# A change to a kernel

A Trainium2 kernel in raw Bass. Each change is traced through the code before it is run; then its result is given, and at the end why.

## The inputs

The reference program's inputs, by name, type and shape:

~~~text
x: float32 [8, 256, 256]
ctx_1024: float32 [8, 77, 256]
L0_xattn_sa_wq: float32 [256, 256]
L0_xattn_sa_bq: float32 [256]
L0_xattn_sa_wk: float32 [256, 256]
L0_xattn_sa_bk: float32 [256]
L0_xattn_sa_wv: float32 [256, 256]
L0_xattn_sa_bv: float32 [256]
L0_xattn_sa_wo: float32 [256, 256]
L0_xattn_sa_bo: float32 [256]
L0_xattn_ca_wq: float32 [256, 256]
L0_xattn_ca_bq: float32 [256]
L0_xattn_ca_wk: float32 [256, 256]
L0_xattn_ca_bk: float32 [256]
L0_xattn_ca_wv: float32 [256, 256]
L0_xattn_ca_bv: float32 [256]
L0_xattn_ca_wo: float32 [256, 256]
L0_xattn_ca_bo: float32 [256]
L0_xattn_ln1_g: float32 [256]
L0_xattn_ln1_b: float32 [256]
L0_xattn_ln2_g: float32 [256]
L0_xattn_ln2_b: float32 [256]
L0_xattn_ln3_g: float32 [256]
L0_xattn_ln3_b: float32 [256]
L0_xattn_router_w: float32 [256, 8]
L0_xattn_router_b: float32 [8]
L0_xattn_e_w1: float32 [8, 256, 1024]
L0_xattn_e_b1: float32 [8, 1024]
L0_xattn_e_w2: float32 [8, 1024, 256]
L0_xattn_e_b2: float32 [8, 256]
~~~

## The kernel

This version passes the check below. Parts that the changes do not touch are left out, as marked.

~~~python
from contextlib import ExitStack
import concourse.bass as bass
from concourse import mybir
ALU = mybir.AluOpType
ACT = mybir.ActivationFunctionType
AX = mybir.AxisListType.X
F32 = mybir.dt.float32
BF16 = mybir.dt.bfloat16
I32 = mybir.dt.int32
U32 = mybir.dt.uint32
P = 128
B, S, D = 8, 256, 256
H = 16
HD = D // H
SE = 77
E, FF, TOPK = 8, 1024, 2
T = B * S
QT_N = S // P
DC = D // P
FC = FF // P
HC = H // DC
STRIPS = 4
EPS = 1e-5
MASKED = -1e30
ROW = D + 2
REGION = T + P
NBLK = T * TOPK // P + E - 1
NDUMMY = NBLK - T * TOPK // P
XS_ROWS = E * REGION + NDUMMY * P
Y_PAD = T * TOPK
Y_ROWS = Y_PAD + (E + NDUMMY) * P
UA, UB = 12, 8
UNITS = UA + UB
SB = 3
TB = 3
LAG = 4
# ... lines 37 to 42 stand in the diff
def b_unit(m):
    q, c, par = m // 4, m // 2 % 2, m % 2
    return c, q, range(4 * par, 4 * par + 4), SE
def head_of(c, slot):
    return c * HC + 2 * (slot % STRIPS) + slot // STRIPS
class WorkUse:
    def __init__(self, n, at, had):
        self.bank, self.filled, self.had = n % 2, at(n + 1), had
class Unit:
    def __init__(self, what, n, pos, at, at_half, freed, after):
        self.kind, self.b, self.m = what
        self.bank, self.turn = pos % SB, n % 2
        self.done, self.turn_done, self.freed, self.after = at(n + 1), at_half(n // 2 + 1), freed, after
# ... lines 56 to 80 left out
def batch_script(loop):
# ... lines 82 to 84 left out
    def numbered(steps, i, bank_step, unit_step):
# ... lines 86 to 90 left out
        for name, what in steps:
            if name == "scores":
                kind, b, m = what
# ... lines 94 to 130 left out
    last = [(name, what) for name, what in turn_steps(*batches(TURN1 - 1)) if name not in no_bank | {"scores", "turn", "values"}][-2:]
# ... lines 132 to 136 left out
class Chain:
    def __init__(self, eng, sem, per, turns):
        self.eng, self.sem, self.per, self.turns, self.n, self.i = eng, sem, per, turns, 0, None
    def enter(self, i):
        self.i, self.before = i, self.n
    def leave(self):
        assert self.n - self.before == self.per, ("links in the loop", self.n - self.before)
        self.n, self.i = self.before + self.per * self.turns, None
    def link(self, ins):
        self.n += 1
        ins.then_inc(self.sem, 1)
        self.eng.wait_ge(self.sem, self.n if self.i is None else self.n + self.per * self.i)
def decoder_layer(nc, t, out):
    ctx = ExitStack()
    with ctx:
        def sb(name, shape, dt=F32):
            return ctx.enter_context(nc.sbuf_tensor(name, shape, dt))
        def sem(name):
# ... lines 155 to 161 stand in the diff
        SHARED = 5120
        shared = sb("shared", [P, SHARED])
        at = [0]
        def part(n):
            at[0] += n
            assert at[0] <= SHARED, at[0]
            return shared[:, at[0] - n:at[0]]
        wA = {k: part(DC * D).rearrange("p (k n) -> p k n", k=DC) for k in ("wq", "wk", "wv", "wo")}
        x_in = part(QT_N * D).rearrange("p (t d) -> p t d", t=QT_N)
        xres = part(QT_N * D).rearrange("p (t d) -> p t d", t=QT_N)
        qT = part(DC * S).rearrange("p (c n) -> p c n", c=DC)
        kT = part(DC * S).rearrange("p (c n) -> p c n", c=DC)
        vz = part(QT_N * H * 32).rearrange("p (t n) -> p t n", t=QT_N)
        at[0] = 0
        xb = [part(ROW) for _ in range(RING)]
        b2b = [part(D) for _ in range(RING)]
# ... lines 178 to 183 stand in the diff
        wB = {k: sb(f"{k}_cross", [P, DC, D]) for k in ("wq", "wk", "wv", "wo")}
        vecs = {k: sb(k, [P, D]) for k in ("bvA", "boA", "bvB", "boB", "g1", "be1", "g2", "be2", "g3", "be3")}
        rw = sb("router_w", [P, DC, E])
        rb = sb("router_b", [P, E])
        bias_rows, b1_rows = w2[0:4 * DC, E - 1, 0, 0:P], w2[0:E * FC, E - 1, 1, 0:P]
        bias = sb("bias", [P, 4 * DC])
        b1 = sb("b1", [P, E * FC])
        xT = sb("xT", [P, DC, S])
        q2T = sb("q2T", [P, DC, S])
        x1 = sb("x1", [P, QT_N, D])
        x1res = sb("x1res", [P, QT_N, D])
        ctx_in = sb("ctx_in", [SE, D])
# ... lines 196 to 202 left out
        sums = {k: sb(f"sums{k}", [P, QT_N, H]) for k in "AB"}
        rinv = {k: sb(f"rinv{k}", [P, QT_N, H]) for k in "AB"}
# ... lines 205 to 207 left out
        rows = sb("rows", [P, TOPK, QT_N, ROW])
        y_b = rows[:, 1, :, 0:D]
        stats = {k: sb(f"stats{k}", [P, QT_N, 6]) for k in "AB"}
        mv = {k: sb(f"mv{k}", [P, QT_N, 2]) for k in "AB"}
        var = {k: sb(f"var{k}", [P, QT_N]) for k in "AB"}
        rstd = {k: sb(f"rstd{k}", [P, QT_N]) for k in "AB"}
# ... lines 214 to 227 left out
        run = sb("run", [P, E])
        run1 = sb("run1", [P, E])
        base = sb("base", [P, E])
        place = sb("place", [P, QT_N, E])
        picked = sb("picked", [P, E])
        slotf = sb("slotf", [P, TOPK, QT_N])
        slot = sb("slot", [P, TOPK, QT_N], U32)
        idf = sb("idf", [P, TOPK, QT_N])
# ... lines 236 to 238 left out
        before = sb("before", [P, P], BF16)
        onesb = sb("onesb", [P, P], BF16)
        hmask = sb("hmask", [P, HC])
# ... lines 242 to 249 stand in the diff
        ones8 = sb("ones8", [P, E])
        cum = sb("cum", [P, E])
        blk_row = sb("blk_row", [P, NBLK], I32)
        blk_e = sb("blk_e", [P, NBLK], I32)
        pad_row = sb("pad_row", [P, E], I32)
        bank = [ctx.enter_context(nc.psum_tensor(f"bank{k}", [P, 512], F32)) for k in range(8)]
        s_bank, t_bank, w_bank, o_bank = bank[0:SB], bank[SB:5], bank[5:7], bank[7]
        consts_dve = sem("consts_dve")
        consts_pool = sem("consts_pool")
        pool_own = sem("pool_own")
        pool_late = sem("pool_late")
        dve_own = sem("dve_own")
# ... lines 262 to 268 stand in the diff
        x_loaded, ctx_loaded = sem("x_loaded"), sem("ctx_loaded")
        work_filled = sem("work_filled")
        xT_ready, xres_ready = sem("xT_ready"), sem("xres_ready")
        q_ready, kT_ready, kz_ready, vz_ready = sem("q_ready"), sem("kT_ready"), sem("kz_ready"), sem("vz_ready")
        cT_ready, k2T_ready, k2z_ready, v2z_ready = sem("cT_ready"), sem("k2T_ready"), sem("k2z_ready"), sem("v2z_ready")
# ... lines 274 to 278 left out
        rinv_ready, rT_ready, rexp_ready, oT_ready = ({k: sem(f"{n}{k}") for k in "AB"} for n in
                                                      ("rinv_ready", "rT_ready", "rexp_ready", "oT_ready"))
# ... lines 281 to 287 stand in the diff
        logits_ready, places_ready = sem("logits_ready"), sem("places_ready")
# ... lines 289 to 307 stand in the diff
            taken.update({"rT" + k: rT_ready[k], "R" + k: rexp_ready[k], "wo" + k: sum_ready[k]})
# ... lines 309 to 314 stand in the diff
                sp.dma_start(x_in, t["x"][bass.ds(b, 1), :, :].rearrange("a (t p) d -> p (a t) d", p=P)).then_inc(x_loaded, 16)
# ... lines 316 to 344 stand in the diff
                load_x(b)
            def next_ctx(b):
# ... lines 347 to 377 stand in the diff
                e = sp.value_load(blk_e[0:1, bass.ds(j, 1)], min_val=0, max_val=E - 1)
                sp.dma_start(xb[slot_], xs_dram[bass.ds(r, P), :]).then_inc(blk_loaded[slot_], 16)
                sp.dma_start(b2b[slot_], t["e_b2"][bass.ds(e, 1), :].to_broadcast([P, D])).then_inc(blk_loaded[slot_], 16)
            for j in range(RING):
                load_block(j, j)
            with sp.Fori(0, (NBLK - RING) // RING) as i:
                for s in range(RING):
                    sp.wait_ge(y_written[s], 16 * i + 16)
                    load_block(i * RING + RING + s, s)
            for j in range(NBLK // RING * RING, NBLK):
                sp.wait_ge(y_written[j % RING], 16 * (j // RING))
# ... lines 389 to 414 stand in the diff
                if w.had is not None:
                    name, b = w.had
                    pe.wait_ge(taken[name], b + 1)
                return w_bank[w.bank]
            def turn4(w, src):
                o = open_bank(w)
                for c in range(DC):
                    for tt in range(QT_N):
                        last = nc.tensor.transpose(o[:, c * S + tt * P:c * S + tt * P + P], src[:, tt, c * P:c * P + P], ident[:, :])
                last.then_inc(work_filled, 1)
            def across(w, wt, src, n):
                o = open_bank(w)
                for c in range(DC):
                    for k in range(DC):
                        last = nc.tensor.matmul(o[:, c * n:c * n + n], wt[:, k, c * P:c * P + P], src[:, k, :], start=k == 0, stop=k == DC - 1)
                last.then_inc(work_filled, 1)
            def along(w, wt, src):
                o = open_bank(w)
                for tt in range(QT_N):
                    for k in range(DC):
                        last = nc.tensor.matmul(o[:, tt * D:tt * D + D], src[:, k, tt * P:tt * P + P], wt[:, k, :], start=k == 0, stop=k == DC - 1)
                last.then_inc(work_filled, 1)
            def scores(u):
                if u.freed is not None:
                    pe.wait_ge(probs_ready, u.freed)
                o = s_bank[u.bank]
                if u.kind == "A":
# ... lines 442 to 448 stand in the diff
                    nc.tensor.matmul(o3[:, :, keys - P:keys], identb[:, :], causal[:, None, :].to_broadcast([P, n, P]),
                                     start=False, stop=True).then_inc(scores_ready, 1)
                else:
# ... lines 452 to 458 stand in the diff
                pe.wait_ge(probs_ready, u.done)
                if u.turn_freed is not None:
                    pe.wait_ge(probsT_ready[u.turn], u.turn_freed)
                o, p = t_bank[u.turn], probs[u.bank]
                for j in range(4):
                    if u.kind == "A":
# ... lines 465 to 468 left out
            def values(u):
                pe.wait_ge(probsT_ready[u.turn], u.turn_done)
                p = probsT[u.bank]
                if u.m == 0:
                    pe.wait_ge(vz_ready if u.kind == "A" else v2z_ready, u.b + 1)
                    if u.after is not None:
                        pe.wait_ge(oT_ready[u.after[0]], u.after[1] + 1)
# ... lines 476 to 503 left out
            pe.wait_ge(consts_pool, 1)
            pe.wait_ge(consts_dve, 1)
            pe.wait_ge(rows_loaded, 16 * 5)
            nc.tensor.transpose(t_bank[0][:, 0:4 * DC], bias_rows, ident[0:4 * DC, 0:4 * DC])
            nc.tensor.transpose(t_bank[1][:, 0:E * FC], b1_rows, ident[0:E * FC, 0:E * FC]).then_inc(bias_turned, 1)
            scope = ExitStack()
            for name, what, w in batch_script(lambda: scope.enter_context(pe.Fori(0, NL))):
                if name == "leave":
                    scope.close()
                elif name == "xT":
                    pe.wait_ge(x_loaded, what * 16 + 16)
# ... lines 515 to 524 stand in the diff
                    if isinstance(what, int) and what == 0:
                        pe.wait_ge(wB_loaded, 16 * 5)
# ... lines 527 to 530 left out
                elif name == "k2":
                    pe.wait_ge(cT_ready, what + 1)
                    across(w, wB["wk"], cT, SE)
# ... lines 534 to 536 left out
                        last = nc.tensor.matmul(o[0:SE, 0:D], cT[:, k, :], wB["wv"][:, k, :], start=k == 0, stop=k == DC - 1)
# ... lines 538 to 544 left out
                elif name == "x2T":
                    pe.wait_ge(x2_ready, what + 1)
# ... lines 547 to 564 left out
                elif name in ("woA", "woB"):
                    pe.wait_ge(oT_ready[name[-1]], what + 1)
# ... lines 567 to 573 left out
            h_bank, g_bank, x_bank, y_bank = bank[0:2], bank[2:4], bank[4], bank[6:8]
            def block_T(j, s):
                pe.wait_ge(blk_loaded[s], 32 * (j // RING) + 32 if isinstance(j, int) else j[1] * 32 + j[2] // RING * 32 + 32)
# ... lines 577 to 607 left out
            def down(j, e):
                n = j if isinstance(j, int) else j[2]
                pe.wait_ge(gelu_ready, jval(j, 1))
                if n > 1:
                    pe.wait_ge(y_ready, jval(j, -1))
# ... lines 613 to 624 left out
            pe.wait_ge(experts_loaded, 16 * (2 * E - 3))
# ... lines 626 to 631 left out
            turns = (NBLK - 2) // RING
            with pe.Fori(0, turns) as i:
                for s in range(RING):
                    step(("loop", i, s + 1), ("loop", i, s), ("loop", i, s + 2))
            for j in range(turns * RING + 1, NBLK):
                step(j, j - 1, j + 1 if j + 1 < NBLK else None)
            turn_h(NBLK - 1)
# ... lines 639 to 648 stand in the diff
            act.wait_ge(bias_ready, 1)
            def shifted(w, dst, n, col):
                act.wait_ge(work_filled, w.filled)
                for c in range(DC):
                    last = nc.scalar.activation(dst[:, c, :], w_bank[w.bank][:, c * n:c * n + n], ACT.Identity, bias=bias[:, col + c:col + c + 1])
# ... lines 654 to 656 left out
            for name, what, w in batch_script(lambda: scope.enter_context(act.Fori(0, NL))):
# ... lines 658 to 660 left out
                elif name in ("xT", "x1T", "x2T"):
                    ready = {"xT": xT_ready, "x1T": x1T_ready, "x2T": x2T_ready}[name]
                    act.wait_ge(work_filled, w.filled)
                    ins = nc.scalar.copy(flat(xT), w_bank[w.bank][:, :])
# ... lines 665 to 671 stand in the diff
                    act.wait_ge(work_filled, w.filled)
                    ins = nc.scalar.copy(flat(cT), w_bank[w.bank][:, 0:DC * SE])
# ... lines 674 to 680 stand in the diff
                    act.wait_ge(work_filled, w.filled)
                    ins = nc.scalar.copy(rT[:, :], w_bank[w.bank][0:H, 0:S])
# ... lines 683 to 687 left out
                elif name == "scores":
# ... lines 689 to 691 left out
                    c, q, heads, keys = a_unit(u.m) if u.kind == "A" else b_unit(u.m)
# ... lines 693 to 697 left out
                elif name == "turn":
                    u = what
                    if turns_on(u.kind, u.m) == "act":
                        act.wait_ge(turned, u.done)
                        n = P if u.kind == "A" else SE
                        nc.scalar.copy(probsT[u.bank][0:n, :], t_bank[u.turn][0:n, :]).then_inc(probsT_ready[u.turn], 1)
                elif name == "route":
                    act.wait_ge(rmax_ready, b + 1)
                    for tt in range(QT_N):
                        last = nc.scalar.activation(etop[:, tt, :], top[:, tt, :], ACT.Exp, bias=ntop[:, tt:tt + 1], accum_out=esum[:, tt:tt + 1])
                    last.then_inc(rexps_ready, 1)
# ... lines 709 to 714 stand in the diff
            def take_x(j):
                act.wait_ge(xbT_filled, jv(j, 1))
                nc.scalar.copy(xbT.rearrange("p c n -> p (c n)"), x_bank[:, 0:D]).then_inc(xbT_ready, 1)
            def gelu(j):
                e = act.value_load(blk_e[0:1, bass.ds(jv(j, 0), 1)], min_val=0, max_val=E - 1)
                act.wait_ge(hT_filled, jv(j, 1))
                for f in range(FC):
                    last = nc.scalar.activation(gT[:, f, :], g_bank[f // 4][:, f % 4 * P:f % 4 * P + P], ACT.Gelu, bias=b1[:, bass.ds(e * FC + f, 1)])
# ... lines 723 to 736 left out
        def _(pool):
            own = Chain(pool, pool_own, POOL_LINKS, NL)
            gp = nc.gpsimd
# ... lines 740 to 744 left out
            own.link(gp.affine_select(out=causal[:, :], in_=causal[:, :], compare_op=ALU.is_ge, fill=MASKED, base=0, pattern=[[-1, P]], channel_multiplier=1))
            own.link(gp.memset(before[:, :], 1.0))
            own.link(gp.affine_select(out=before[:, :], in_=before[:, :], compare_op=ALU.is_gt, fill=0.0, base=0, pattern=[[1, P]], channel_multiplier=-1))
            hm = hmask[:, :].rearrange("p (a s) -> p a s", a=2)
            own.link(gp.memset(hmask[:, :], 1.0))
            own.link(gp.affine_select(out=hm, in_=hm, compare_op=ALU.is_ge, fill=0.0, base=0, pattern=[[-HD, 2], [-2 * HD, STRIPS]], channel_multiplier=1))
            own.link(gp.affine_select(out=hm, in_=hm, compare_op=ALU.is_ge, fill=0.0, base=HD - 1, pattern=[[HD, 2], [2 * HD, STRIPS]], channel_multiplier=-1))
            own.link(gp.memset(spread[:, :, :], 1.0))
            own.link(gp.affine_select(out=spread[:, :, :], in_=spread[:, :, :], compare_op=ALU.is_ge, fill=0.0, base=0, pattern=[[P, DC], [1, P]], channel_multiplier=-HD))
            own.link(gp.affine_select(out=spread[:, :, :], in_=spread[:, :, :], compare_op=ALU.is_ge, fill=0.0, base=HD - 1, pattern=[[-P, DC], [-1, P]], channel_multiplier=HD))
            own.link(gp.iota(iota8[:, :], pattern=[[1, E]], base=0, channel_multiplier=0, allow_small_or_imprecise_dtypes=True))
            own.link(gp.iota(base[:, :], pattern=[[REGION, E]], base=0, channel_multiplier=0, allow_small_or_imprecise_dtypes=True))
# ... lines 757 to 767 stand in the diff
                own.enter(i)
                return i
            for name, what, w in batch_script(loop):
                b = what
                first = isinstance(b, int) and b == 0
                if name == "leave":
# ... lines 774 to 779 stand in the diff
                    gp.tensor_tensor(xres, x_in, two(vecs["boA"]), ALU.add).then_inc(xres_ready, 1)
                elif name in ("k", "k2"):
# ... lines 782 to 795 stand in the diff
                    pool.wait_ge(x1_ready, b + 1)
                    if not first:
                        pool.wait_ge(sum_ready["B"], b)
                    gp.tensor_tensor(x1res[:, :, :], x1[:, :, :], two(vecs["boB"]), ALU.add).then_inc(x1res_ready, 1)
                elif name == "zB":
                    pool.wait_ge(z_ready["B"], b + 1)
# ... lines 802 to 811 stand in the diff
                    pool.sem_inc(held["pool"], 1)
                    for k in range(TOPK):
                        for tt in range(QT_N):
                            gp.indirect_dma_start(out=xs_dram, out_offset=bass.IndirectOffsetOnAxis(ap=slot[:, k, tt:tt + 1], axis=0),
                                                  in_=rows[:, k, tt, :], in_offset=None).then_inc(dispatched, 16)
            def put(j):
                n = j if isinstance(j, int) else j[2]
                s = n % RING
                pool.wait_ge(y_ready, j + 1 if isinstance(j, int) else j[1] * RING + (j[2] + 1))
                pool.sem_inc(held["pool"], 1)
                gp.indirect_dma_start(out=y_dram, out_offset=bass.IndirectOffsetOnAxis(ap=xb[s][:, D:D + 1].bitcast(U32), axis=0),
                                      in_=xb[s][:, 0:D], in_offset=None).then_inc(y_written[s], 16)
            turns = NBLK // RING
            with pool.Fori(0, turns) as i:
                for s in range(RING):
# ... lines 827 to 843 stand in the diff
            v = nc.vector
            own = Chain(dve, dve_own, DVE_LINKS, NL)
            v.memset(onesb[:, :], 1.0)
            v.memset(half[:, :], -0.5)
            v.memset(ones8[:, :], 1.0)
            v.memset(vz, 0.0)
# ... lines 850 to 856 stand in the diff
                dve.wait_ge(resem, b + 1)
                if k == "B" and not first:
                    dve.wait_ge(dispatched, b * (16 * QT_N * TOPK))
                ins = v.tensor_tensor(y, w_bank[w.bank][:, :].rearrange("p (t d) -> p t d", t=QT_N), res, ALU.add)
                ins.then_inc(sum_ready[k], 1)
                dve.wait_ge(sum_ready[k], b + 1)
                for tt in range(QT_N):
                    ins = v.bn_stats(stats[k][:, tt, :], y[:, tt, :])
                own.link(ins)
                dve.sem_inc(held["dve"], 1)
                for tt in range(QT_N):
                    ins = v.bn_aggr(mv[k][:, tt, :], stats[k][:, tt, :])
                own.link(ins)
                v.tensor_scalar(var[k][:, :], mv[k][:, :, 1], EPS, None, ALU.add).then_inc(var_ready[k], 1)
# ... lines 871 to 888 left out
            def loop():
                i = scope.enter_context(dve.Fori(0, NL))
                own.enter(i)
                return i
            for name, what, w in batch_script(loop):
                b = what
                first = isinstance(b, int) and b == 0
# ... lines 896 to 899 left out
                    scaled_q(w, qT, 0, q_ready)
                elif name == "q2":
# ... lines 902 to 912 stand in the diff
                    u = what
                    dve.wait_ge(scores_ready, u.done)
                    c, q, heads, keys = a_unit(u.m) if u.kind == "A" else b_unit(u.m)
                    n = len(heads)
                    v.tensor_reduce(nmax[u.bank][:, 0:n], s_bank[u.bank][:, 0:n * keys].rearrange("p (h k) -> p h k", h=n), AX, ALU.max, negate=True).then_inc(max_ready, 1)
                elif name == "turn":
                    u = what
                    if turns_on(u.kind, u.m) == "dve":
                        dve.wait_ge(turned, u.done)
                        n = P if u.kind == "A" else SE
# ... lines 923 to 929 left out
                elif name in ("oTA", "oTB"):
# ... lines 931 to 933 left out
                    v.tensor_tensor(oT[:, :, :].rearrange("p c n -> p (c n)"), o_bank[:, :], rexp[:, :, :].rearrange("p c n -> p (c n)"), ALU.mult).then_inc(oT_ready[k], 1)
# ... lines 935 to 942 left out
                elif name == "route":
# ... lines 944 to 951 left out
                    v.tensor_scalar(ntop[:, :], top[:, :, 0], -1.0, None, ALU.mult).then_inc(rmax_ready, 1)
# ... lines 953 to 960 left out
                    v.tensor_tensor(member[:, :, :], hot[0][:, :, :], hot[1][:, :, :], ALU.add).then_inc(member_ready, 1)
# ... lines 962 to 971 left out
                elif name == "rank":
                    dve.wait_ge(work_filled, w.filled)
                    o = w_bank[w.bank]
                    own.link(v.tensor_tensor(run1[:, :], run[:, :], o[:, 2 * E:3 * E], ALU.add))
                    v.tensor_tensor(place[:, 0, :], o[:, 0:E], run[:, :], ALU.add)
                    own.link(v.tensor_tensor(place[:, 1, :], o[:, E:2 * E], run1[:, :], ALU.add))
                    v.tensor_tensor(run[:, :], run1[:, :], o[:, 3 * E:4 * E], ALU.add).then_inc(places_ready, 1)
                    for k in range(TOPK):
                        for tt in range(QT_N):
                            own.link(v.tensor_tensor(picked[:, :], hot[k][:, tt, :], place[:, tt, :], ALU.mult))
                            own.link(v.tensor_reduce(slotf[:, k, tt:tt + 1], picked[:, :], AX, ALU.add))
                    if not first:
                        dve.wait_ge(dispatched, b * (16 * QT_N * TOPK))
                    v.tensor_copy(slot[:, :, :], slotf[:, :, :])
# ... lines 986 to 992 stand in the diff
            own.link(v.tensor_single_scalar(nbi[:, :], nbi[:, :], P.bit_length() - 1, ALU.arith_shift_right))
            own.link(v.tensor_copy(nb[:, :], nbi[:, :]))
            own.link(v.tensor_tensor_scan(cum[:, :], ones8[:, :], nb[:, :], 0.0, ALU.mult, ALU.add))
            wide = lambda x: x[:, None, :].to_broadcast([P, NBLK, E])
            own.link(v.tensor_tensor(ge, jgrid[:, :, None].to_broadcast([P, NBLK, E]), wide(cum), ALU.is_ge))
            own.link(v.tensor_reduce(blkf, ge, AX, ALU.add))
            own.link(v.tensor_tensor(ge, ge, wide(nb), ALU.mult))
            own.link(v.tensor_reduce(skipped, ge, AX, ALU.add))
            own.link(v.tensor_tensor(skipped, jgrid[:, :], skipped, ALU.subtract))
            own.link(v.tensor_scalar(skipped, skipped, float(P), None, ALU.mult))
# ... lines 1003 to 1009 stand in the diff
                n = j if isinstance(j, int) else j[2]
                for h in range(2):
                    dve.wait_ge(h_filled, 2 * jv(j, 0) + h + 1)
                    if n > 0 and h == 0:
                        dve.wait_ge(hT_filled, jv(j, 0))
                    v.tensor_copy(hid[:, h * 512:h * 512 + 512], h_bank[h][:, :]).then_inc(h_ready, 1)
            def take_y(j):
# ... lines 1017 to 1024 stand in the diff
                moe.enter(i)
                for s in range(RING):
                    take_h(("loop", i, s + 1))
                    take_y(("loop", i, s))
                moe.leave()
            for j in range(turns * RING + 1, NBLK):
# ... lines 1031 to 1059 stand in the diff
_SHORT = {"ctx": "ctx_1024", "x": "x"}
_LAYER = ["sa_wq", "sa_bq", "sa_wk", "sa_bk", "sa_wv", "sa_bv", "sa_wo", "sa_bo", "ca_wq", "ca_bq", "ca_wk", "ca_bk", "ca_wv", "ca_bv",
          "ca_wo", "ca_bo", "ln1_g", "ln1_b", "ln2_g", "ln2_b", "ln3_g", "ln3_b", "router_w", "router_b", "e_w1", "e_b1", "e_w2", "e_b2"]
# ... lines 1063 to 1077 left out
~~~

## The check

Each version is built for the chip and then run in the instruction-level simulator with its race detector on. The run must end, and the outputs must be finite and agree with the reference within bounds. A version can fail by a data race, a semaphore race, a deadlock, NaN or inf, wrong values, a read of memory that it has not written, or a refusal by the build. The simulator fills memory that was never written with NaN and refuses most reads of bytes that still belong to an earlier tile.

## Change 1, to the kernel above

~~~diff
--- before.py
+++ after.py
@@ -37,6 +37,7 @@
 TURN0, TURN1 = 1, B - 2
 NL = TURN1 - TURN0
 RING = 4
+TAIL = 4
 def a_unit(m):
     c, r = divmod(m, 6)
     return (c, 0, range(4 * r, 4 * r + 4), P) if r < 2 else (c, 1, range(2 * r - 4, 2 * r - 2), S)
@@ -155,7 +156,6 @@
             return ctx.enter_context(nc.semaphore(name))
         xs_dram = nc.dram_tensor("dispatched", (XS_ROWS, ROW), F32, kind="Internal").ap()
         y_dram = nc.dram_tensor("expert_rows", (Y_ROWS, D), F32, kind="Internal").ap()
-        x2_dram = nc.dram_tensor("x2_rows", (T, D), F32, kind="Internal").ap()
         w1 = sb("w1", [P, DC, E, FF])
         w2 = sb("w2", [P, E, FC, D])
         kz = w2[:, E - 2:E, :, :]
@@ -178,6 +178,8 @@
         xbT = part(DC * P).rearrange("p (c n) -> p c n", c=DC)
         hid = part(FF)
         gT = part(FF).rearrange("p (f n) -> p f n", f=FC)
+        pad_rows = shared[:, at[0] - 2 * FF - DC * P:at[0] - 2 * FF - DC * P + E * ROW].rearrange("p (e d) -> p e d", e=E)
+        y_sum = part(D)
         ge = part(NBLK * E).rearrange("p (j e) -> p j e", j=NBLK)
         skipped, blkf = part(NBLK), part(NBLK)
         y_a = xres
@@ -242,8 +244,7 @@
         spread = sb("spread", [H, DC, P])
         iota8 = sb("iota8", [P, E])
         half = sb("half", [P, QT_N])
-        padmeta = sb("padmeta", [P, E + NDUMMY, 2])
-        filler = vecs["boA"]
+        dummy_meta = sb("dummy_meta", [P, NDUMMY, 2])
         jgrid = sb("jgrid", [P, NBLK])
         nb = sb("nb", [P, E])
         nbi = sb("nbi", [P, E], I32)
@@ -262,7 +263,8 @@
         dve_moe = sem("dve_moe")
         dve_tail = sem("dve_tail")
         act_own = sem("act_own")
-        wA_loaded, wB_loaded, vec_loaded = sem("wA_loaded"), sem("wB_loaded"), sem("vec_loaded")
+        wqk_loaded, wvo_loaded, wB_loaded = sem("wqk_loaded"), sem("wvo_loaded"), sem("wB_loaded")
+        vecA_loaded, vec_loaded = sem("vecA_loaded"), sem("vec_loaded")
         rows_loaded = sem("rows_loaded")
         bias_turned, bias_ready = sem("bias_turned"), sem("bias_ready")
         experts_loaded, late_loaded = sem("experts_loaded"), sem("late_loaded")
@@ -281,7 +283,6 @@
         var_ready, rstd_ready, z_ready = ({k: sem(f"{n}{k}") for k in "AB"} for n in
                                           ("var_ready", "rstd_ready", "z_ready"))
         x1_ready, x1res_ready, x2_ready, rows_ready = sem("x1_ready"), sem("x1res_ready"), sem("x2_ready"), sem("rows_ready")
-        x2_stored = sem("x2_stored")
         rmax_ready, rexps_ready, pdif_ready, pexp_ready = sem("rmax_ready"), sem("rexps_ready"), sem("pdif_ready"), sem("pexp_ready")
         held = {k: sem(f"held_{k}") for k in ("pool", "dve")}
         sum_ready = {k: sem(f"sum_ready{k}") for k in "AB"}
@@ -289,19 +290,20 @@
         member_ready, slots_ready = sem("member_ready"), sem("slots_ready")
         dispatched = sem("dispatched_rows")
         dummies_written, pads_written, tables_ready = sem("dummies_written"), sem("pads_written"), sem("tables_ready")
+        pad_rows_ready, ends_ready = sem("pad_rows_ready"), sem("ends_ready")
         blk_loaded = [sem(f"blk_loaded{k}") for k in range(RING)]
         y_written = [sem(f"y_written{k}") for k in range(RING)]
         xbT_filled, xbT_ready = sem("xbT_filled"), sem("xbT_ready")
         h_filled, h_ready = sem("h_filled"), sem("h_ready")
         hT_filled, gelu_ready = sem("hT_filled"), sem("gelu_ready")
         yb_filled, y_ready = sem("yb_filled"), sem("y_ready")
-        parts_loaded = [sem(f"parts_loaded{k}") for k in range(2)]
+        parts_loaded = [sem(f"parts_loaded{k}") for k in range(TAIL)]
         tail_var, tail_rstd, tail_z, tail_out = sem("tail_var"), sem("tail_rstd"), sem("tail_z"), sem("tail_out")
-        out_written = [sem(f"out_written{k}") for k in range(2)]
+        out_written = [sem(f"out_written{k}") for k in range(TAIL)]
         w1_flat = w1[:, :, :, :].rearrange("p k e f -> p (k e f)")
         G = QT_N * D
-        tail_y = [w1_flat[:, 3 * G * s:3 * G * s + 2 * G].rearrange("p (k t d) -> p k t d", k=TOPK, t=QT_N) for s in range(2)]
-        tail_x = [w1_flat[:, 3 * G * s + 2 * G:3 * G * s + 3 * G].rearrange("p (t d) -> p t d", t=QT_N) for s in range(2)]
+        tail_y = [w1_flat[:, TOPK * G * s:TOPK * G * (s + 1)].rearrange("p (k t d) -> p k t d", k=TOPK, t=QT_N) for s in range(TAIL)]
+        tail_x = [y[:, 0, :, :] for y in tail_y]
         taken = {"xT": xT_ready, "q": q_ready, "k": kT_ready, "v": vz_ready, "cT": cT_ready, "k2": k2T_ready, "v2": v2z_ready, "x1T": x1T_ready,
                  "q2": q2_ready, "x2T": x2T_ready, "route": logits_ready, "rank": places_ready}
         for k in "AB":
@@ -309,6 +311,12 @@
         block = ctx.enter_context(nc.Block())
         def turns_on(kind, m):
             return "act" if kind == "A" and len(a_unit(m)[2]) == 2 else "dve"
+        def write_pads(eng, experts):
+            eng.wait_ge(pad_rows_ready, 1)
+            eng.wait_ge(ends_ready, 1)
+            for e in experts:
+                r = eng.value_load(pad_row[0:1, e:e + 1], min_val=e * REGION, max_val=e * REGION + T)
+                eng.dma_start(xs_dram[bass.ds(r, P), :], pad_rows[:, e, :]).then_inc(pads_written, 16)
         @block.sync
         def _(sp):
             def load_x(b):
@@ -316,29 +324,19 @@
             def load_ctx(b):
                 sp.dma_start(ctx_in[:, :], t["ctx"][bass.ds(b, 1), :, :].rearrange("a s d -> s (a d)")).then_inc(ctx_loaded, 16)
             load_x(0)
-            for k in ("wq", "wk", "wv", "wo"):
-                sp.dma_start(wA[k], t[f"sa_{k}"].rearrange("(k p) n -> p k n", p=P)).then_inc(wA_loaded, 16)
-                if k == "wq":
-                    for n, v in enumerate(("sa_bq", "sa_bk", "ca_bq", "ca_bk")):
-                        sp.dma_start(w2[DC * n:DC * n + DC, E - 1, 0, 0:P], t[v].rearrange("(c p) -> c p", p=P)).then_inc(rows_loaded, 16)
-                    sp.dma_start(b1_rows, t["e_b1"].rearrange("e (f p) -> (e f) p", p=P)).then_inc(rows_loaded, 16)
+            for n, v in enumerate(("sa_bq", "sa_bk", "ca_bq", "ca_bk")):
+                sp.dma_start(w2[DC * n:DC * n + DC, E - 1, 0, 0:P], t[v].rearrange("(c p) -> c p", p=P)).then_inc(rows_loaded, 16)
+            sp.dma_start(b1_rows, t["e_b1"].rearrange("e (f p) -> (e f) p", p=P)).then_inc(rows_loaded, 16)
+            for k, loaded in (("wk", wqk_loaded), ("wq", wqk_loaded), ("wv", wvo_loaded), ("wo", wvo_loaded)):
+                sp.dma_start(wA[k], t[f"sa_{k}"].rearrange("(k p) n -> p k n", p=P)).then_inc(loaded, 16)
             for k, v in (("bvA", "sa_bv"), ("boA", "sa_bo"), ("g1", "ln1_g"), ("be1", "ln1_b"), ("bvB", "ca_bv"), ("boB", "ca_bo"),
                          ("g2", "ln2_g"), ("be2", "ln2_b"), ("g3", "ln3_g"), ("be3", "ln3_b")):
-                sp.dma_start(vecs[k][:, :], t[v].rearrange("(a n) -> a n", a=1).to_broadcast([P, D])).then_inc(vec_loaded, 16)
+                sp.dma_start(vecs[k][:, :], t[v].rearrange("(a n) -> a n", a=1).to_broadcast([P, D])).then_inc(vecA_loaded if k[-1] == "A" else vec_loaded, 16)
             sp.dma_start(rb[:, :], t["router_b"].rearrange("(a n) -> a n", a=1).to_broadcast([P, E])).then_inc(vec_loaded, 16)
             load_ctx(0)
-            for k in ("wq", "wk", "wv", "wo"):
+            for k in ("wk", "wv", "wq", "wo"):
                 sp.dma_start(wB[k][:, :, :], t[f"ca_{k}"].rearrange("(k p) n -> p k n", p=P)).then_inc(wB_loaded, 16)
             sp.dma_start(rw[:, :, :], t["router_w"].rearrange("(k p) n -> p k n", p=P)).then_inc(wB_loaded, 16)
-            sp.wait_ge(consts_pool, 1)
-            sp.wait_ge(vec_loaded, 16 * 11)
-            dummy = xs_dram[E * REGION:XS_ROWS, :].rearrange("(n p) d -> p n d", p=P)
-            for n in range(NDUMMY):
-                sp.dma_start(dummy[:, n, 0:D], filler[:, :]).then_inc(dummies_written, 16)
-            sp.dma_start(dummy[:, :, D:ROW], padmeta[:, E:E + NDUMMY, :]).then_inc(dummies_written, 16)
-            def store_x2(b):
-                sp.wait_ge(x2_ready, b + 1)
-                sp.dma_start(x2_dram[bass.ds(b * S, S), :].rearrange("(t p) d -> p t d", p=P), rows[:, 0, :, 0:D]).then_inc(x2_stored, 16)
             def next_x(b):
                 sp.wait_ge(xT_ready, b)
                 sp.wait_ge(xres_ready, b)
@@ -347,31 +345,33 @@
                 sp.wait_ge(cT_ready, b)
                 load_ctx(b)
             next_x(1)
+            for e in range(E):
+                sp.dma_start(w1[:, :, e, :], t["e_w1"][e, :, :].rearrange("(k p) n -> p k n", p=P)).then_inc(experts_loaded, 16)
+                if e < E - 3:
+                    sp.dma_start(w2[:, e, :, :], t["e_w2"][e, :, :].rearrange("(f p) n -> p f n", p=P)).then_inc(experts_loaded, 16)
+            sp.wait_ge(consts_pool, 1)
+            sp.wait_ge(vecA_loaded, 16 * 2)
+            dummy = xs_dram[E * REGION:XS_ROWS, :].rearrange("(n p) d -> p n d", p=P)
+            for n in range(NDUMMY):
+                sp.dma_start(dummy[:, n, 0:D], vecs["boA"][:, :]).then_inc(dummies_written, 16)
+            sp.dma_start(dummy[:, :, D:ROW], dummy_meta[:, :, :]).then_inc(dummies_written, 16)
             next_x(2)
             next_ctx(1)
             next_x(3)
             next_ctx(2)
             with sp.Fori(0, NL - 1) as i:
-                store_x2(i)
                 next_x(i + 4)
                 next_ctx(i + 3)
-            store_x2(NL - 1)
             next_ctx(B - 1)
-            store_x2(NL)
             sp.wait_ge(rT_ready["A"], B)
             for e in (E - 2, E - 1):
                 sp.dma_start(w2[:, e, :, :], t["e_w2"][e, :, :].rearrange("(f p) n -> p f n", p=P)).then_inc(late_loaded, 16)
-            store_x2(B - 2)
             sp.wait_ge(oT_ready["B"], B)
             sp.dma_start(w2[:, E - 3, :, :], t["e_w2"][E - 3, :, :].rearrange("(f p) n -> p f n", p=P)).then_inc(late_loaded, 16)
-            store_x2(B - 1)
+            write_pads(sp, range(0, E // 2))
             sp.wait_ge(tables_ready, 1)
-            for e in range(E):
-                r = sp.value_load(pad_row[0:1, e:e + 1], min_val=e * REGION, max_val=e * REGION + T)
-                sp.dma_start(xs_dram[bass.ds(r, P), 0:D], filler[:, :]).then_inc(pads_written, 16)
-                sp.dma_start(xs_dram[bass.ds(r, P), D:ROW], padmeta[:, e, :]).then_inc(pads_written, 16)
             sp.wait_ge(dummies_written, 16 * (NDUMMY + 1))
-            sp.wait_ge(pads_written, 16 * 2 * E)
+            sp.wait_ge(pads_written, 16 * E)
             sp.wait_ge(dispatched, 16 * QT_N * TOPK * B)
             def load_block(j, slot_):
                 r = sp.value_load(blk_row[0:1, bass.ds(j, 1)], min_val=0, max_val=XS_ROWS - P)
@@ -389,26 +389,25 @@
                 load_block(j, j % RING)
             for s in range(RING):
                 sp.wait_ge(y_written[s], 16 * len(range(s, NBLK, RING)))
-            sp.wait_ge(x2_stored, 16 * B)
             def load_parts(g, s):
                 for k in range(TOPK):
                     sp.dma_start(tail_y[s][:, k, :, :], y_dram[bass.ds(g * S + k * T, S), :].rearrange("(t p) d -> p t d", p=P)).then_inc(parts_loaded[s], 16)
-                sp.dma_start(tail_x[s], x2_dram[bass.ds(g * S, S), :].rearrange("(t p) d -> p t d", p=P)).then_inc(parts_loaded[s], 16)
             def store(g, s):
                 sp.dma_start(out[bass.ds(g, 1), :, :].rearrange("a (t p) d -> p (a t) d", p=P), tail_x[s]).then_inc(out_written[s], 16)
-            load_parts(0, 0)
-            load_parts(1, 1)
-            with sp.Fori(0, B // 2 - 1) as i:
-                for s in range(2):
-                    sp.wait_ge(tail_out, 2 * i + s + 1)
-                    store(2 * i + s, s)
+            for s in range(TAIL):
+                load_parts(s, s)
+            with sp.Fori(0, B // TAIL - 1) as i:
+                for s in range(TAIL):
+                    sp.wait_ge(tail_out, TAIL * i + (s + 1))
+                    store(TAIL * i + s, s)
+                for s in range(TAIL):
                     sp.wait_ge(out_written[s], 16 * i + 16)
-                    load_parts(2 * i + s + 2, s)
-            for s in range(2):
-                sp.wait_ge(tail_out, B - 2 + s + 1)
-                store(B - 2 + s, s)
-            for s in range(2):
-                sp.wait_ge(out_written[s], 16 * (B // 2))
+                    load_parts(TAIL * i + (s + TAIL), s)
+            for s in range(TAIL):
+                sp.wait_ge(tail_out, B - TAIL + s + 1)
+                store(B - TAIL + s, s)
+            for s in range(TAIL):
+                sp.wait_ge(out_written[s], 16 * (B // TAIL))
         @block.tensor
         def _(pe):
             def open_bank(w):
@@ -442,7 +441,8 @@
                     c, q, heads, keys = a_unit(u.m)
                     if u.m == 0:
                         pe.wait_ge(q_ready, u.b + 1)
-                        pe.wait_ge(kz_ready, u.b + 1)
+                    if u.m % (UA // DC) == 0:
+                        pe.wait_ge(kz_ready, DC * u.b + (c + 1))
                     n = len(heads)
                     o3 = o[:, :].rearrange("p (h k) -> p h k", h=n)
                     nc.tensor.matmul(o3, qT[:, c, q * P:q * P + P], kz[:, c, heads[0]:heads[0] + n, 0:keys], start=True, stop=False)
@@ -452,7 +452,7 @@
                     c, q, heads, keys = b_unit(u.m)
                     if u.m == 0:
                         pe.wait_ge(q2_ready, u.b + 1)
-                        pe.wait_ge(k2z_ready, u.b + 1)
+                        pe.wait_ge(k2z_ready, DC * u.b + DC)
                     nc.tensor.matmul(o[:, 0:4 * SE].rearrange("p (h k) -> p h k", h=4), q2T[:, c, q * P:q * P + P],
                                      k2z[:, c, heads[0]:heads[0] + 4, :], start=True, stop=True).then_inc(scores_ready, 1)
             def turn(u):
@@ -515,10 +515,12 @@
                     turn4(w, x_in)
                 elif name in ("q", "k"):
                     if isinstance(what, int) and what == 0 and name == "k":
-                        pe.wait_ge(wA_loaded, 16 * 4)
+                        pe.wait_ge(wqk_loaded, 16 * 2)
                     pe.wait_ge(xT_ready, what + 1)
                     across(w, wA["w" + name], xT, S)
                 elif name == "v":
+                    if isinstance(what, int) and what == 0:
+                        pe.wait_ge(wvo_loaded, 16 * 2)
                     along(w, wA["wv"], xT)
                 elif name == "cT":
                     o = open_bank(w)
@@ -639,10 +641,6 @@
             down(NBLK - 1, load_e(NBLK - 1))
         @block.scalar
         def _(act):
-            for e in range(E):
-                act.dma_start(w1[:, :, e, :], t["e_w1"][e, :, :].rearrange("(k p) n -> p k n", p=P)).then_inc(experts_loaded, 16)
-                if e < E - 3:
-                    act.dma_start(w2[:, e, :, :], t["e_w2"][e, :, :].rearrange("(f p) n -> p f n", p=P)).then_inc(experts_loaded, 16)
             act.wait_ge(bias_turned, 1)
             nc.scalar.copy(bias[:, :], t_bank[0][:, 0:4 * DC])
             nc.scalar.copy(b1[:, :], t_bank[1][:, 0:E * FC]).then_inc(bias_ready, 1)
@@ -665,7 +663,7 @@
                     ins.then_inc(ready, 1)
                 elif name == "k":
                     if not (isinstance(b, int) and b == 0):
-                        act.wait_ge(kz_ready, b)
+                        act.wait_ge(kz_ready, DC * b)
                     ins = shifted(w, kT, S, DC)
                     ins.then_inc(kT_ready, 1)
                 elif name == "cT":
@@ -674,7 +672,7 @@
                     ins.then_inc(cT_ready, 1)
                 elif name == "k2":
                     if not (isinstance(b, int) and b == 0):
-                        act.wait_ge(k2z_ready, b)
+                        act.wait_ge(k2z_ready, DC * b)
                     ins = shifted(w, k2T, SE, 3 * DC)
                     ins.then_inc(k2T_ready, 1)
                 elif name in ("rTA", "rTB"):
@@ -709,6 +707,7 @@
                 elif name == "gate":
                     act.wait_ge(pdif_ready, b + 1)
                     nc.scalar.activation(pexp[:, :], pdif[:, :], ACT.Exp).then_inc(pexp_ready, 1)
+            write_pads(act, range(E // 2, E))
             h_bank, g_bank, x_bank, y_bank = bank[0:2], bank[2:4], bank[4], bank[6:8]
             def jv(j, add):
                 return j + add if isinstance(j, int) else j[1] * RING + (j[2] + add)
@@ -757,11 +756,10 @@
             own.link(gp.iota(run[:, :], pattern=[[REGION, E]], base=0, channel_multiplier=0, allow_small_or_imprecise_dtypes=True))
             own.link(gp.iota(idf[:, :, :], pattern=[[T, TOPK], [P, QT_N]], base=0, channel_multiplier=1, allow_small_or_imprecise_dtypes=True))
             own.link(gp.iota(jgrid[:, :], pattern=[[1, NBLK]], base=0, channel_multiplier=0, allow_small_or_imprecise_dtypes=True))
-            own.link(gp.memset(padmeta[:, :, :], 0.0))
-            gp.iota(padmeta[:, :, 0:1].bitcast(I32), pattern=[[P, E + NDUMMY], [0, 1]], base=Y_PAD, channel_multiplier=1).then_inc(consts_pool, 1)
+            own.link(gp.memset(dummy_meta[:, :, :], 0.0))
+            gp.iota(dummy_meta[:, :, 0:1].bitcast(I32), pattern=[[P, NDUMMY], [0, 1]], base=Y_PAD + E * P, channel_multiplier=1).then_inc(consts_pool, 1)
             def two(x):
                 return x[:, None, :].to_broadcast([P, QT_N, D])
-            pool.wait_ge(vec_loaded, 16 * 11)
             scope = ExitStack()
             def loop():
                 i = scope.enter_context(pool.Fori(0, NL))
@@ -774,6 +772,8 @@
                     own.leave()
                     scope.close()
                 elif name == "xres":
+                    if first:
+                        pool.wait_ge(vecA_loaded, 16 * 2)
                     pool.wait_ge(x_loaded, b * 16 + 16)
                     if not first:
                         pool.wait_ge(x1_ready, b)
@@ -782,14 +782,15 @@
                     src, dst, n, got, put = (kT, kz, S, kT_ready, kz_ready) if name == "k" else (k2T, k2z, SE, k2T_ready, k2z_ready)
                     pool.wait_ge(got, b + 1)
                     for c in range(DC):
-                        last = gp.tensor_tensor(dst[:, c, :, :], src[:, c, None, :].to_broadcast([P, HC, n]), hmask[:, :, None].to_broadcast([P, HC, n]), ALU.mult)
-                    last.then_inc(put, 1)
+                        gp.tensor_tensor(dst[:, c, :, :], src[:, c, None, :].to_broadcast([P, HC, n]), hmask[:, :, None].to_broadcast([P, HC, n]), ALU.mult).then_inc(put, 1)
                 elif name in ("nA", "nB"):
                     k = name[-1]
                     pool.wait_ge(var_ready[k], b + 1)
                     gp.tensor_tensor(rstd[k][:, :], var[k][:, :], half[:, :], ALU.pow).then_inc(rstd_ready[k], 1)
                 elif name == "zA":
                     pool.wait_ge(z_ready["A"], b + 1)
+                    if first:
+                        pool.wait_ge(vec_loaded, 16 * 9)
                     own.link(gp.tensor_tensor(y_a, y_a, two(vecs["g1"]), ALU.mult))
                     gp.tensor_tensor(x1[:, :, :], y_a, two(vecs["be1"]), ALU.add).then_inc(x1_ready, 1)
                 elif name == "x1res":
@@ -802,10 +803,13 @@
                     own.link(gp.tensor_tensor(y_b, y_b, two(vecs["g2"]), ALU.mult))
                     if not first:
                         pool.wait_ge(dispatched, b * (16 * QT_N * TOPK))
-                        pool.wait_ge(x2_stored, b * 16)
                     gp.tensor_tensor(rows[:, 0, :, 0:D], y_b, two(vecs["be2"]), ALU.add).then_inc(x2_ready, 1)
                     pool.wait_ge(x2_ready, b + 1)
                     gp.tensor_tensor(y_b, y_b, two(vecs["be2"]), ALU.add).then_inc(rows_ready, 1)
+                    if isinstance(b, int) and b == B - 2:
+                        pool.wait_ge(oT_ready["A"], B)
+                        own.link(gp.memset(pad_rows, 0.0))
+                        gp.iota(pad_rows[:, :, D:D + 1].bitcast(I32), pattern=[[P, E], [0, 1]], base=Y_PAD, channel_multiplier=1).then_inc(pad_rows_ready, 1)
                 elif name == "rank":
                     pool.wait_ge(slots_ready, b + 1)
                     pool.wait_ge(rows_ready, b + 1)
@@ -827,17 +831,22 @@
                     put(("loop", i, s))
             for j in range(turns * RING, NBLK):
                 put(j)
-            late = Chain(pool, pool_late, 2, B // 2)
-            def finish(n, g, s):
+            late = Chain(pool, pool_late, TAIL, B // TAIL)
+            def raised(n, s):
+                k = "AB"[s % 2]
                 pool.wait_ge(tail_var, n)
-                gp.tensor_tensor(rstd["A"][:, :], var["A"][:, :], half[:, :], ALU.pow).then_inc(tail_rstd, 1)
+                gp.tensor_tensor(rstd[k][:, :], var[k][:, :], half[:, :], ALU.pow).then_inc(tail_rstd, 1)
+            def finish(n, s):
                 pool.wait_ge(tail_z, n)
                 late.link(gp.tensor_tensor(tail_x[s], tail_x[s], two(vecs["g3"]), ALU.mult))
                 gp.tensor_tensor(tail_x[s], tail_x[s], two(vecs["be3"]), ALU.add).then_inc(tail_out, 1)
-            with pool.Fori(0, B // 2) as i:
+            with pool.Fori(0, B // TAIL) as i:
                 late.enter(i)
-                for s in range(2):
-                    finish(2 * i + s + 1, None, s)
+                for s in range(TAIL + 1):
+                    if s < TAIL:
+                        raised(TAIL * i + (s + 1), s)
+                    if s > 0:
+                        finish(TAIL * i + s, s - 1)
                 late.leave()
         @block.vector
         def _(dve):
@@ -850,7 +859,6 @@
             v.memset(v2z[:, :], 0.0).then_inc(consts_dve, 1)
             dve.wait_ge(consts_dve, 1)
             dve.wait_ge(consts_pool, 1)
-            dve.wait_ge(vec_loaded, 16 * 11)
             dve.wait_ge(bias_ready, 1)
             def norm(k, y, res, resem, b, first, w):
                 dve.wait_ge(work_filled, w.filled)
@@ -902,11 +910,15 @@
                     scaled_q(w, q2T, 2 * DC, q2_ready)
                 elif name == "v":
                     dve.wait_ge(work_filled, w.filled)
+                    if first:
+                        dve.wait_ge(vecA_loaded, 16 * 2)
                     for tt in range(QT_N):
                         ins = spread_v(vz[:, tt, :], w_bank[w.bank][:, tt * D:tt * D + D], vecs["bvA"], P)
                     ins.then_inc(vz_ready, 1)
                 elif name == "v2":
                     dve.wait_ge(work_filled, w.filled)
+                    if first:
+                        dve.wait_ge(vec_loaded, 16 * 9)
                     ins = spread_v(v2z[:, :], w_bank[w.bank][0:SE, 0:D], vecs["bvB"], SE)
                     ins.then_inc(v2z_ready, 1)
                 elif name == "scores":
@@ -986,7 +998,7 @@
                     v.tensor_copy(rows[:, :, :, D:D + 1].bitcast(I32), idf[:, :, :, None])
                     own.link(v.tensor_copy(rows[:, :, :, D + 1:D + 2], cw[:, :, :, None]))
                     v.tensor_scalar(idf[:, :, :], idf[:, :, :], float(S), None, ALU.add).then_inc(slots_ready, 1)
-            own.link(v.tensor_copy(pad_row[:, :], run[:, :]))
+            v.tensor_copy(pad_row[:, :], run[:, :]).then_inc(ends_ready, 1)
             own.link(v.tensor_tensor(nb[:, :], run[:, :], base[:, :], ALU.subtract))
             own.link(v.tensor_scalar(nb[:, :], nb[:, :], float(P - 1), None, ALU.add))
             own.link(v.tensor_copy(nbi[:, :], nb[:, :]))
@@ -1003,7 +1015,7 @@
             own.link(v.scalar_tensor_tensor(out=blk_row[:, :], in0=blkf, scalar=float(REGION), in1=skipped, op0=ALU.mult, op1=ALU.add))
             v.tensor_scalar(blk_e[:, :], blkf, float(E - 1), None, ALU.min).then_inc(tables_ready, 1)
             h_bank, y_bank = bank[0:2], bank[6:8]
-            moe = Chain(dve, dve_moe, RING, (NBLK - 2) // RING)
+            moe = Chain(dve, dve_moe, 2 * RING, (NBLK - 2) // RING)
             def jv(j, add):
                 return j + add if isinstance(j, int) else j[1] * RING + (j[2] + add)
             def take_h(j):
@@ -1017,8 +1029,10 @@
                 n = j if isinstance(j, int) else j[2]
                 s = n % RING
                 dve.wait_ge(yb_filled, jv(j, 1))
-                moe.link(v.tensor_tensor(xb[s][:, 0:D], y_bank[n % 2][:, 0:D], b2b[s], ALU.add))
-                v.tensor_scalar(xb[s][:, 0:D], xb[s][:, 0:D], xb[s][:, D + 1:D + 2], None, ALU.mult).then_inc(y_ready, 1)
+                moe.link(v.tensor_tensor(y_sum, y_bank[n % 2][:, 0:D], b2b[s], ALU.add))
+                moe.link(v.tensor_scalar(y_sum, y_sum, xb[s][:, D + 1:D + 2], None, ALU.mult))
+                v.scalar_tensor_tensor(out=xb[s][:, 0:D], in0=xb[s][:, 0:D], scalar=1.0 / TOPK, in1=y_sum, op0=ALU.mult, op1=ALU.add).then_inc(y_ready, 1)
+                dve.wait_ge(y_ready, jv(j, 1))
             take_h(0)
             turns = (NBLK - 2) // RING
             with dve.Fori(0, turns) as i:
@@ -1031,29 +1045,33 @@
                 take_h(j)
                 take_y(j - 1)
             take_y(NBLK - 1)
-            tail = Chain(dve, dve_tail, 8, B // 2)
+            tail = Chain(dve, dve_tail, 3 * TAIL, B // TAIL)
             def total(i, s):
-                dve.wait_ge(parts_loaded[s], i * 48 + 48)
+                k = "AB"[s % 2]
+                dve.wait_ge(parts_loaded[s], i * 32 + 32)
                 x = tail_x[s]
-                tail.link(v.tensor_tensor(tail_y[s][:, 0, :, :], tail_y[s][:, 0, :, :], tail_y[s][:, 1, :, :], ALU.add))
-                tail.link(v.tensor_tensor(x, x, tail_y[s][:, 0, :, :], ALU.add))
+                tail.link(v.tensor_tensor(x, x, tail_y[s][:, 1, :, :], ALU.add))
                 for tt in range(QT_N):
-                    ins = v.bn_stats(stats["A"][:, tt, :], x[:, tt, :])
+                    ins = v.bn_stats(stats[k][:, tt, :], x[:, tt, :])
                 tail.link(ins)
                 dve.sem_inc(held["dve"], 1)
                 for tt in range(QT_N):
-                    ins = v.bn_aggr(mv["A"][:, tt, :], stats["A"][:, tt, :])
+                    ins = v.bn_aggr(mv[k][:, tt, :], stats[k][:, tt, :])
                 tail.link(ins)
-                ins = v.tensor_scalar(var["A"][:, :], mv["A"][:, :, 1], EPS, None, ALU.add)
-                ins.then_inc(tail_var, 1)
-                dve.wait_ge(tail_rstd, 2 * i + s + 1)
+                v.tensor_scalar(var[k][:, :], mv[k][:, :, 1], EPS, None, ALU.add).then_inc(tail_var, 1)
+            def scaled(i, s):
+                k, x = "AB"[s % 2], tail_x[s]
+                dve.wait_ge(tail_rstd, TAIL * i + (s + 1))
                 for tt in range(QT_N):
-                    ins = v.tensor_scalar(x[:, tt, :], x[:, tt, :], mv["A"][:, tt, 0:1], rstd["A"][:, tt:tt + 1], ALU.subtract, ALU.mult)
+                    ins = v.tensor_scalar(x[:, tt, :], x[:, tt, :], mv[k][:, tt, 0:1], rstd[k][:, tt:tt + 1], ALU.subtract, ALU.mult)
                 ins.then_inc(tail_z, 1)
-            with dve.Fori(0, B // 2) as i:
+            with dve.Fori(0, B // TAIL) as i:
                 tail.enter(i)
-                for s in range(2):
-                    total(i, s)
+                for s in range(TAIL + 1):
+                    if s < TAIL:
+                        total(i, s)
+                    if s > 0:
+                        scaled(i, s - 1)
                 tail.leave()
 DVE_LINKS = 24
 POOL_LINKS = 2
~~~

### Trace

1. Hunks in order.
- `TAIL = 4`. `x2_dram` goes. `pad_rows` overlays part of `shared`, and `y_sum` is new there. `padmeta` becomes `dummy_meta`.
- Load semaphores split into `wqk_loaded`, `wvo_loaded`, `vecA_loaded`. `x2_stored` goes. `pad_rows_ready` and `ends_ready` are added.
- Tail slots, `parts_loaded` and `out_written` go to four; `tail_x` aliases `tail_y[:, 0]`.
- `write_pads` on SP and ACT. SP loads are reordered and expert loads move from ACT to SP.
- `kz_ready` and `k2z_ready` count DC per batch.
- Pool fills `pad_rows` in `zB` of batch B-2.
- DVE: later vector waits, the x2 residual added in `take_y`, a pipelined tail.

2. Space in `shared`, second layout in floats: xb 0..1032, b2b ..2056, xbT ..2312, hid ..3336, gT ..4360. `pad_rows` starts at 4360-2048-256 = 2056 and has 8*258 = 2064, ending at 4120. `y_sum` ends at 4616, `ge` (39*8 = 312) at 4928, the two 39s at 5006. The limit is 5120, so it fits, and pads miss xb, b2b, `y_sum` and `ge`.

3. What does `pad_rows` cover in the first layout? wA 0..2048, x_in ..2560, xres ..3072, qT ..3584, kT ..4096, vz ..5120. So it covers x_in, xres (also `y_a`), qT, kT and 24 columns of vz. `pool.wait_ge(oT_ready["A"], B)` closes x_in, qT, kT and vz: the last A values have been consumed. It alone does not close `y_a`, because the A norm of batch 7 reads xres after `woA`, and `zA` reads it again.

4. Does `zA`(7) precede `zB`(6) on Pool? The script body is left out. The printed SP loop, in its old form, pairs `store_x2(i)`, `next_x(i + 4)` (which waits for xT and xres of batch i+3) and `next_ctx(i + 3)` (cT of i+2), over turns 1 to 5. That fits a turn t holding x2 of t-1, A of t+1 and xres of t+2. `xres` waits `x1_ready` of the preceding batch, so `zA`(t+1) must be earlier in the same Pool stream than `xres`(t+2). By that pattern `zA`(7) lies in turn 6 and `zB`(6) in turn 7. The printed lines support the safe order but do not prove it; this is the main uncertainty. In that order `z_ready["A"]` has ordered the DVE's last use of `y_a`, and Pool's own reads come earlier and are covered by its wait on `x2_ready` in `zB`, ahead of the memset.

5. Pad contents: memset zero, `own.link`, then iota ids 4096+128e+p, released by `pad_rows_ready`. The links stand outside the loop because b is an int there, so POOL_LINKS = 2 holds. Weight is 0 and data 0, so results are finite. `pad_row` is published by `ends_ready`; the following DVE op reads `run` and needs no link to it. SP handles experts 0..3 and ACT 4..7, one DMA each, and the wait `16 * E` = 128 is the full total. xbT, hid and gT are first rewritten after blocks load, and SP waits for `pads_written` before that.

6. Dummies: NDUMMY = 7, ids from 4096+1024 up to 6015, and Y_ROWS = 4096+1920 = 6016. In range. `boA` is covered by `vecA_loaded` 32.

7. Load counts: keys ending in A are `bvA` and `boA`, giving 32. The other eight and `rb` give nine, matching `16 * 9`. First users: `xres` on Pool and `v` on DVE wait for vecA; `zA` and `v2` wait for the nine. `boB` (x1res) follows `zA`, whose `x1_ready` it waits on; `rb` in route follows `v2`. PE waits 32 of `wqk_loaded` at `k` and 32 of `wvo_loaded` at `v`, before wo. Experts: 8+5 = 13, equal to `2 * E - 3`. The bias rows in w2 slot 7 are untouched, since early w2 loads stop at e = 4. SP's first blocking wait, `next_x(1)`, follows every load that batch 0's xT and xres need, so there is no cycle.

8. `kz_ready`: batch b brings it to 2b+1, then 2b+2. PE waits 2b+1 at m = 0 (c = 0) and 2b+2 at m = 6 (c = 1). ACT's overwrite of kT waits 2b, all earlier halves. k2z waits 2b+2. Both increments come from one engine, in order. The left-out lines show no other waiter in print.

9. `take_y`: the sum goes to `y_sum`, is linked, scaled by the weight, linked, then xb/2 + `y_sum` goes to xb. Both dispatched copies carry x2 (`rows[:, 0]` and `y_b`), and two halves restore the residual. Links per turn: 2*4 = 8 = `2 * RING`. The added `y_ready` wait orders reuse of `y_sum`. PE's transpose of xb is a cause of `yb_filled`, so the overwrite is ordered. All operands are fp32; only the first reads PSUM, one input.

10. Does removing `x2_stored` leave an unordered read? Pool's wait guarded the removed store's read, and SP's wait guarded the tail loads of `x2_dram`, which are removed too.

11. Tail, SP: slots take 4*1024 floats of w1's 16384, after all `y_written`. Blocks 0..3 load; the one loop trip stores 0..3 at `tail_out` 1..4, waits `out_written` 16 and loads 4..7; then stores at 5..8, and a final 32. `parts_loaded` is 32 then 64, matching `i * 32 + 32`.

12. Tail, DVE: total0, total1, scaled0, total2, scaled1, total3, scaled2, scaled3. Links 3*4 = 12 per trip. Could total2 overwrite var A early? scaled0 has waited `tail_rstd` 1, so Pool has read it. Could Pool's raised(2) overwrite rstd A early? It waits `tail_var` 3, raised by an op after scaled0 on the strictly FIFO VectorE queue, with linked waits between. Pool does raised0, raised1, finish0, raised2; each wait is met by earlier DVE work, so no cycle. `late` links: 4 per trip, equal to TAIL. The second trip starts with total(4) after scaled3, so the A set is free.

13. The riskiest access is Pool's memset of `pad_rows` over `y_a`. It is closed by the inferred script order of step 4 plus the wait on `oT_ready["A"]`. All counts and constants agree elsewhere. The forecast is a pass, with a data race or wrong values as the alternative if that order is otherwise.

Verdict before the run: it passes the check (chance of passing: 77 in 100).

### Result

The version passed the check.

## Why change 1 passed

A near version failed with a data race:

~~~text
RaceCondition: Single-core race (core 0)
WRITE(shared) without proper synchronization with prior op READ(shared) which is DVE instruction #795, but this WRITE is only synchronized with DVE instructions through #794.
Prior Instruction I-5574 : DVE TensorScalarPtr wait:S[dve_moe]>=R[DVE_tmp_5571] out=[dt.float32@shared_set:[[5120, 128], [1, 256]]] in=[dt.float32@shared_set:[[5120, 128], [1, 256]], 0.5, dt.float32@shared_set+4360:[[5120, 128], [1, 256]]] op0=AluOpType.mult reverse0=False op1=AluOpType.add reverse1=False apply_transpose=False is_tensor_scalar_addr=False is_scalar_tensor_tensor=True is_tensor_tensor_scan=False negate_second_output=False  update:S[y_ready]++1
[cut]
~~~

From that version to this one:

~~~diff
--- before.py
+++ after.py
@@ -1033,4 +1033,5 @@
                 moe.link(v.tensor_scalar(y_sum, y_sum, xb[s][:, D + 1:D + 2], None, ALU.mult))
                 v.scalar_tensor_tensor(out=xb[s][:, 0:D], in0=xb[s][:, 0:D], scalar=1.0 / TOPK, in1=y_sum, op0=ALU.mult, op1=ALU.add).then_inc(y_ready, 1)
+                dve.wait_ge(y_ready, jv(j, 1))
             take_h(0)
             turns = (NBLK - 2) // RING
~~~

The easiest place to break was the new single buffer `y_sum` in `take_y`. The last op reads `y_sum` into `xb[s]`. The next `take_y` overwrites `y_sum`, and no `moe.link` follows that read. `dve.wait_ge(y_ready, jv(j, 1))` makes DVE see the read complete first.

The near version lacks only this line. Its message names the prior op as the multiply-add with 0.5, reading `shared_set+4360`, which is `y_sum` (floats 4360 to 4616), and incrementing `y_ready`. A later WRITE was synchronized only through #794, one short of #795. The writer is not printed; it is likely the next block's `tensor_tensor` into `y_sum`.

The other waits do not cover it. `down` waits `jval(j, -1)` on `y_ready`, and only for `n > 1`, so `yb_filled` for block j implies at most that block j-2 has finished, not j-1. The two links cover the add and the scaling, not the final read. The message thus shows the checker's rule: DVE program order alone does not order this write after the read. The Trainium skill's Vector engine page describes a same-engine read-after-write hazard; it does not say that this write-after-read fails on silicon, and the near version on a chip is not run.

The overlay of `pad_rows`, the split load counts and the four-slot tail also passed in the simulator.

The trace in hindsight. The forecast was right. Step 9 decided the place the near version broke: it noted that the `y_ready` wait orders reuse of `y_sum`, though briefly, without showing why `yb_filled` is too weak.

One detail of step 4 is false: the old SP loop is `sp.Fori(0, NL - 1)` with `NL` = 5, so it has four trips, `i` = 0 to 3, and under the step's own pairing covers turns 1 to 4, not 1 to 5. The pattern that the step draws from it does not depend on that count. 

Step 4 rested on left-out script lines: the order of `zA`(7) before `zB`(6) was inferred from the SP loop, and step 13 ranked that overlay riskiest. The simulator pass supports that no race was detected there; it does not print the order. Recounts hold: `pad_rows` 2056 to 4120, `y_sum` to 4616, 8 links per expert turn, 12 per tail trip, 13 expert loads, and dummy ids up to 6015 of 6016.

To carry over. When a change adds one scratch buffer reused each block on DVE, check that its last reader, not only its writers, is covered by a completion wait before the next overwrite, and count how many blocks back the cross-engine waits really reach.
